# A change to a kernel

A Trainium2 kernel in raw Bass. Each change is traced through the code before it is run; then its result is given, and at the end why.

## The inputs

From the reference program:

~~~python
kernel_name = 'mk_seq_postln_d1_jaxref_r4_95c1f3'
~~~

The reference program's inputs, by name, type and shape:

~~~text
L0_attn_x: float32 [8, 1024, 256]
L0_attn_w_q: float32 [256, 256]
L0_attn_s_q: float32 []
L0_attn_b_q: float32 [256]
L0_attn_w_k: float32 [256, 256]
L0_attn_s_k: float32 []
L0_attn_b_k: float32 [256]
L0_attn_w_v: float32 [256, 256]
L0_attn_s_v: float32 []
L0_attn_b_v: float32 [256]
L0_attn_w_o: float32 [256, 256]
L0_attn_s_o: float32 []
L0_attn_b_o: float32 [256]
L0_ffn_w_gate: float32 [704, 256]
L0_ffn_w_up: float32 [704, 256]
L0_ffn_w_down: float32 [256, 704]
~~~

## The kernel

This version passes the check below. Parts that the changes do not touch are left out, as marked.

~~~python
import itertools
import math
from contextlib import ExitStack
from dataclasses import dataclass
from typing import Callable
import concourse.bass as bass
from concourse import mybir
F32 = mybir.dt.float32
F32R = mybir.dt.float32r
BF16 = mybir.dt.bfloat16
ALU = mybir.AluOpType
ACT = mybir.ActivationFunctionType
AX = mybir.AxisListType
P = 128
BANK = 512
NB, S, H = 8, 1024, 256
T = NB * S
NH, D = 16, 16
I = 704
BLK = 16
# ... lines 21 to 65 left out
class At:
    def __init__(self, r, k, unroll):
        self.r, self.k, self.u = r, k, unroll
    def plus(self, d):
        return At(self.r, self.k + d, self.u)
    def lin(self, a, c=0):
        return a * self.k + c if self.r is None else self.r * (a * self.u) + (a * self.k + c)
    def slot(self, n):
        return self.k % n
    def turn(self, n, a, c=0):
        if self.r is None:
            return a * (self.k // n) + c
        return self.r * (a * (self.u // n)) + (a * (self.k // n) + c)
    def ok(self, n):
        return self.r is not None or 0 <= self.k < n
# ... lines 81 to 89 left out
def wait(eng, sem, n):
    if isinstance(n, int):
        if n > 0:
            eng.wait_ge(sem, n)
    else:
        assert n.min_val > 0
        eng.wait_ge(sem, n)
# ... lines 97 to 110 left out
class MaximaOut:
    def __init__(self, turned_rows, mrow, turned, parted, arrived):
        self.turned_rows, self.mrow, self.turned, self.parted, self.arrived = turned_rows, mrow, turned, parted, arrived
    def turn(self, nc, dve, negmax, i):
        wait(dve, self.parted, i.lin(2))
        nc.vector.transpose(self.turned_rows[:, :], negmax[:, i.slot(RING)]).then_inc(self.turned, 1)
    def part(self, nc, pool, i):
        pool.wait_ge(self.turned, i.lin(1, 1))
        wait(pool, self.arrived, i.lin(ARRIVED))
        nc.gpsimd.tensor_copy(self.mrow[:, 0], self.turned_rows[:, :]).then_inc(self.parted, 1)
        pool.wait_ge(self.parted, i.lin(2, 1))
        nc.gpsimd.tensor_tensor(self.mrow[:, 1], self.turned_rows[:, :], self.mrow[:, 0].bitcast(F32),
                                ALU.subtract).then_inc(self.parted, 1)
# ... lines 124 to 131 left out
def build(nc, x, w_q, s_q, b_q, w_k, s_k, b_k, w_v, s_v, b_v, w_o, s_o, b_o, w_gate, w_up, w_down, out):
    x_tok = x.rearrange("b s h -> (b s) h")
    out_tok = out.rearrange("b s h -> (b s) h")
    qk_dram = nc.dram_tensor("qk_parts", [2, 2, NB, H, S], F32, kind="Internal").ap()
    ctx_dram = nc.dram_tensor("ctx_raw", [NG, P, T], F32, kind="Internal").ap()
    rden_dram = nc.dram_tensor("rden", [NH, T], F32, kind="Internal").ap()
    ready_dram = nc.dram_tensor("ready", [READY, P, 2 * HC * 2 * P], F32, kind="Internal").ap()
    with ExitStack() as ctx:
        sb = lambda name, shape, dt=F32: ctx.enter_context(nc.sbuf_tensor(name, shape, dt))
        sem = lambda name: ctx.enter_context(nc.semaphore(name))
        local = lambda inner: lambda name, shape, dt=F32: inner.enter_context(nc.sbuf_tensor(name, shape, dt))
        ps = ctx.enter_context(nc.psum_tensor("ps", [P, 8, BANK], F32))
# ... lines 144 to 148 left out
        amax_w = sb("amax_w", [P, 3, 8 * H // BLK])
        rcp_w = sb("rcp_w", [P, 3, 8 * H // BLK])
# ... lines 151 to 196 left out
        with ExitStack() as inner:
            second = attend(nc, local(inner), sem, room, qk_dram, vals, ctx_dram, rden_dram, ps, ident,
# ... lines 199 to 202 left out
        with nc.Block() as block:
            @block.sync
            def _(sp):
                first.sync(sp)
                second.sync(sp)
                third.sync(sp, range(TILES_RUN))
            @block.gpsimd
            def _(pool):
                first.gpsimd(pool)
                second.gpsimd(pool)
                third.gpsimd(pool, range(TILES_RUN))
            @block.tensor
            def _(pe):
                first.tensor(pe)
                second.tensor(pe)
                third.tensor(pe, range(FILL, TILES_RUN))
            @block.scalar
            def _(act):
                first.scalar(act)
                second.scalar(act)
                third.scalar(act, range(FILL, TILES_RUN))
            @block.vector
            def _(dve):
                first.vector(dve)
                second.vector(dve)
                third.vector(dve, range(FILL, TILES_RUN))
def project(nc, sb, sem, x_tok, ws, ss, bs, ffn_ws, amax_w, rcp_w, scales_done, qk_dram, vals, ps, ident, wT, s_all, b_col, b_row, numbers, weights_in,
# ... lines 230 to 290 left out
    def sync(sp):
# ... lines 292 to 308 left out
        def stage_weights(job):
            if job is None:
                return
            wait(sp, scales_done, 3 * job)
# ... lines 313 to 316 left out
        for i in chunks():
# ... lines 318 to 321 left out
            for m in range(4):
                sp.wait_ge(qk_split, i.lin(4, m + 1))
                half = qk_dram[m // 2].rearrange("t b (c p) n -> b c p t n", p=P)
                half = half[bass.ds(i.turn(2, 1), 1), m % 2, :, :, i.slot(2) * C:(i.slot(2) + 1) * C]
# ... lines 326 to 352 left out
    def tensor(pe):
# ... lines 354 to 362 left out
        def transpose_x(i):
            pe.wait_ge(x_in[i.slot(2)], i.turn(2, 16, 16))
            wait(pe, xT_ready, i.lin(1))
# ... lines 366 to 370 left out
        def max_unit(i, k):
# ... lines 372 to 377 left out
            wait(pe, max_read, u)
# ... lines 379 to 384 left out
        def queries_and_keys(i, m):
            wait(pe, qk_float, i.lin(4, m - 1))
# ... lines 387 to 395 left out
        def values(i, j):
            if j % 2 == 0:
                wait(pe, v_ready, i.lin(2, j // 2 - 1))
# ... lines 399 to 409 left out
        for i in chunks():
            if i.k == 1:
                weights_by_input(3)
            if 0 < i.k < NCH - 1:
                transpose_x(i.plus(1))
# ... lines 415 to 419 left out
            if i.k == 0:
                queries_and_keys(i, 1)
                transpose_x(i.plus(1))
# ... lines 423 to 441 left out
    def scalar(act):
        def copy_xT(i):
            act.wait_ge(xT_psum, i.lin(1, 1))
            if i.plus(2).ok(NCH):
                load_chunk(act, i.plus(2))
            wait(act, v_psum, i.lin(2, -2))
# ... lines 448 to 454 left out
        def copy_qk(i, m):
            act.wait_ge(qk_psum, i.lin(4, m + 1))
            wait(act, qk_split, i.lin(4, m - 1))
# ... lines 458 to 467 left out
        for i in chunks():
            if i.k == 1:
                copy_weights(3)
            if 0 < i.k < NCH - 1:
                copy_xT(i.plus(1))
            wait(act, qk_stored[i.slot(2)], i.turn(2, 64))
# ... lines 474 to 477 left out
            if i.k == 0:
                copy_xT(i.plus(1))
# ... lines 480 to 482 left out
    def vector(dve):
# ... lines 484 to 491 left out
        def whole_max(group, tiles, done):
            whole, first, second = (a.rearrange("p (h t) -> p h t", t=S // P)[:, :, 0:tiles]
                                    for a in (negmax[:, group], halfmax[:, group, 0], halfmax[:, group, 1]))
            dve.wait_ge(max_read, done)
            nc.vector.tensor_tensor(whole, first, second, ALU.min).then_inc(max_whole, 1)
        def split_x(i):
            dve.wait_ge(xT_ready, i.lin(1, 1))
            nc.vector.tensor_tensor(xl[:, i.slot(2)], xT[:, i.slot(2)], xh[:, i.slot(2)].bitcast(F32),
                                    ALU.subtract).then_inc(x_split, 1)
        def split_weights(m):
            dve.wait_ge(wT_ready, m + 1)
            nc.vector.tensor_tensor(wqk[:, 1, m], ps[:, w_bank(m), :].rearrange("p (c o) -> p c o", c=HC),
                                    wqk[:, 0, m].bitcast(F32), ALU.subtract).then_inc(w_split, 1)
        def split_qk(i, m):
            p = parts[:, i.slot(2), m]
            dve.wait_ge(qk_float, i.lin(4, m + 1))
            nc.vector.tensor_tensor(p[:, 1], qf[:, m % 2], p[:, 0].bitcast(F32),
                                    ALU.subtract).then_inc(qk_split, 1)
        def weight_scales(job):
            if job is None:
                return
            w = staged(job).rearrange("p (n e) -> p n e", e=BLK)
# ... lines 514 to 518 left out
            nc.vector.tensor_scalar(amax_w[0:np_, job, 0:nb], amax_w[0:np_, job, 0:nb], 1.0 / 6.0, 1e-12,
                                    ALU.mult, ALU.max).then_inc(scales_done, 1)
            dve.wait_ge(scales_done, 3 * job + 2)
            nc.vector.reciprocal(rcp_w[0:np_, job, 0:nb], amax_w[0:np_, job, 0:nb]).then_inc(scales_done, 1)
        def values(i, n):
            dve.wait_ge(v_psum, i.lin(2, n + 1))
            for j in (2 * n, 2 * n + 1):
                last = nc.vector.scalar_tensor_tensor(
# ... lines 527 to 529 left out
                    op0=ALU.mult, op1=ALU.add)
# ... lines 531 to 534 left out
        for i in chunks():
            if i.k == TURN:
                dve.wait_ge(max_whole, 1)
                maxima_out.turn(nc, dve, negmax, At(None, 0, RING))
            take_max(i, 0)
            if 0 < i.k < NCH - 1:
                split_x(i.plus(1))
# ... lines 542 to 544 left out
            if i.k == 0:
                split_x(i.plus(1))
# ... lines 547 to 558 left out
            weight_scales(scale_job(i.plus(-1)))
        whole_max(1, LEAD // GH, MU + LEAD)
    return Programs(sync, gpsimd, tensor, scalar, vector)
def ffn_weight_jobs(wgu, wd):
    np_ = wgu.shape[0]
    return [(wgu[:, 0].rearrange("p j (n e) -> p (j n) e", e=BLK), np_, 8 * H // BLK),
            (wgu[:, 1].rearrange("p j (n e) -> p (j n) e", e=BLK), np_, 8 * H // BLK),
            (wd[:, :, :].rearrange("p c (n e) -> p (c n) e", e=BLK), P, HC * I // BLK)]
# ... lines 567 to 576 left out
def load_raw(sp, p, x_tok, ctx_dram, rden_dram, dst, loaded):
# ... lines 578 to 580 left out
    for c in range(HC):
        sp.dma_start(dst[:, 0, c], raw[c, :, :, tokens]).then_inc(loaded, 16)
        sp.dma_start(dst[:, 2, c], rden[c, :, tokens].unsqueeze(1).to_broadcast([NH // HC, D, 2 * P])
# ... lines 584 to 602 left out
def attend(nc, sb, sem, room, qk_dram, vals, ctx_dram, rden_dram, ps, ident, ffn_ws, amax_w, rcp_w,
# ... lines 604 to 655 left out
    def maxima(i, s):
        if s < ST - AHEAD:
            return i.plus(1), 2 * (s + AHEAD)
        return i.plus(2), 2 * (s - (ST - AHEAD))
    def sync(sp):
        projections_done(sp)
        def store(i, qh):
# ... lines 663 to 666 left out
            if qh == 0:
                wait(sp, rden_stored, i.lin(16 * QH))
            sp.dma_start(sums[:, qh], craw[D:P:AV, qh, :].rearrange("h (s n) -> h s n", s=SB)
                         ).then_inc(craw_stored[qh], 16)
        def load_passing(p):
# ... lines 672 to 675 left out
            wait(sp, passing_stored, 16 * p)
# ... lines 677 to 681 left out
        for i in groups():
            if i.ok(NGR - 2):
                wait(sp, pv_done, i.lin(ST))
                load_stacks(sp, i.plus(2), qk_dram, qs, ks, stack_in)
# ... lines 686 to 689 left out
            if i.plus(-1).ok(NGR):
                store_rden(sp, i.plus(-1), rden_dram, sums, rden_ready, rden_stored)
            if i.plus(-NG - 1).ok(READY):
                store_passing(i.k - NG - 1)
            if i.ok(NGR):
                store(i, 0)
            if i.plus(-NG).ok(READY):
                load_passing(i.k - NG)
            if i.ok(NGR - 1):
                maxima_out.into_stack(sp, qs, i.plus(1))
# ... lines 700 to 703 left out
            if i.ok(NGR):
                store(i, 1)
    def tensor(pe):
        def max_due(i, u):
            if u == 0:
                pe.wait_ge(stack_in[i.slot(RING)], i.turn(RING, LOADS, LOADS))
            wait(pe, max_read, item[i.k, u] - 1)
# ... lines 711 to 717 left out
        def score_tile(i, s, n):
# ... lines 719 to 721 left out
            wait(pe, prob_ready, i.lin(ST * GH, scores_due(i, s, n)))
# ... lines 723 to 744 left out
        def values(i, s, half):
            qh, kt = divmod(s, KT)
            cols = slice(half * BANK // 2, (half + 1) * BANK // 2)
            if half == 0:
                pe.wait_ge(prob_ready, i.lin(ST * GH, (s + 1) * GH))
                if kt == 0:
                    wait(pe, craw_ready, i.lin(QH, qh))
# ... lines 752 to 760 left out
        def weights_across(n):
# ... lines 762 to 767 left out
            if piece == 0:
                wait(pe, wt_split, u)
# ... lines 770 to 775 left out
        for i in groups():
            for s in range(ST - 1 if i.k < 0 else 0, ST):
                ahead = (i.plus(1), 0) if s == ST - 1 else (i, s + 1)
                ahead = ahead if ahead[0].ok(NGR) else None
                j, u = maxima(i, s)
                j = j if j.ok(NGR) and i.k >= 0 else None
                max_and_scores(j, u, ahead, 0)
                before = (i, s - 1) if s else (i.plus(-1), ST - 1)
# ... lines 784 to 794 left out
                if before[0].ok(NGR):
                    values(*before, 0)
                max_and_scores(j, u + 1, ahead, 2)
                if before[0].ok(NGR):
# ... lines 799 to 801 left out
    def scalar(act):
        def exps(i, s, tiles):
            wait(act, pv_done, i.lin(ST, s - (PR - 1)))
# ... lines 805 to 809 left out
        def copy_values(i, qh):
            act.wait_ge(pv_done, i.lin(ST, (qh + 1) * KT))
            wait(act, craw_stored[qh], i.lin(32))
            nc.scalar.activation(craw[:, qh], ps[:, PV, :], ACT.Copy).then_inc(craw_ready, 1)
        for i in groups():
            for s in range(ST):
                j, t = (i.plus(1), 0) if s == ST - 1 else (i, s + 1)
                before, qh = (i, s // KT - 1) if s else (i.plus(-1), QH - 1)
                if j.ok(NGR):
                    exps(j, t, range(0, GH - 1))
                if s % KT == 0 and before.ok(NGR):
                    copy_values(before, qh)
                if j.ok(NGR):
# ... lines 823 to 829 left out
    def vector(dve):
        def weights_across(u):
# ... lines 832 to 838 left out
            nc.vector.tensor_tensor(low, across, high.bitcast(F32), ALU.subtract).then_inc(wt_split, 1)
        for i in groups():
            if i.k < 0:
                continue
            for s in range(ST):
# ... lines 844 to 846 left out
                if s == 4 and i.plus(-1).ok(NGR):
                    invert_sums(nc, dve, i.plus(-1), sums, craw_stored, rden_ready)
                j, first = maxima(i, s)
                for u in (first, first + 1):
                    if j.ok(NGR):
# ... lines 852 to 856 left out
                    if s == ST - AHEAD and u == 0 and i.ok(NGR - 1):
                        dve.wait_ge(max_read, item[i.k + 1, MU - 1] + 1)
                        maxima_out.turn(nc, dve, negmax, i.plus(1))
        fill.vector(dve, range(FILL))
    def gpsimd(pool):
# ... lines 862 to 869 left out
        def pass_pair(p):
            pool.wait_ge(passing_in, 80 * (p + 1))
            nc.gpsimd.tensor_tensor(passing[:, 0], passing[:, 0], passing[:, 2],
                                    ALU.mult).then_inc(passing_ready, 1)
# ... lines 874 to 879 left out
            if 0 <= group[0] - 2 - NG < READY:
                pass_pair(group[0] - 2 - NG)
        next_maxima()
        projections_done(pool)
        pool.wait_ge(scales_done, 9)
        for job in range(3):
            pool.wait_ge(ffn_w_in[job], 16)
        for job, half in itertools.product(range(3), range(2)):
            w, np_, nb = ffn_weight_jobs(wgu, wd)[job]
            nb = nb // 2
            blocks = slice(half * nb, (half + 1) * nb)
            w = w[:, blocks]
            norm, mag, tmp = (f[0:np_, 0:nb * BLK].rearrange("p (n e) -> p n e", e=BLK) for f in fq)
            rcp = rcp_w[0:np_, job, blocks].unsqueeze(2).to_broadcast([np_, nb, BLK])
            scale = amax_w[0:np_, job, blocks].unsqueeze(2).to_broadcast([np_, nb, BLK])
            link(nc.gpsimd.tensor_tensor(norm, w, rcp, ALU.mult))
            link(nc.gpsimd.tensor_scalar(w, norm, 0.0, 2.0, ALU.is_gt, ALU.mult))
            link(nc.gpsimd.tensor_tensor(norm, norm, norm, ALU.mult))
            for m, (mid, gain) in enumerate(MIDS):
                dst = mag if m == 0 else tmp
                link(nc.gpsimd.tensor_scalar(dst, norm, mid * mid, gain, ALU.is_gt, ALU.mult))
                if m:
                    link(nc.gpsimd.tensor_tensor(mag, mag, tmp, ALU.add))
            link(nc.gpsimd.tensor_tensor(w, w, mag, ALU.mult))
            link(nc.gpsimd.tensor_tensor(w, w, mag, ALU.subtract))
            link(nc.gpsimd.tensor_tensor(w, w, scale, ALU.mult))
        assert n[0] == FQ_STEPS
        while group[0] < NGR:
            next_maxima()
    return Programs(sync, gpsimd, tensor, scalar, vector)
def feed_buffers(sb):
    IC = (I + P - 1) // P
    NBX, NBH = H // BLK, I // BLK
    stats = sb("stats", [P, 2, 6])
    mv = sb("mv", [P, 3, 2])
    rstd = sb("rstd", [P, 3, 2])
    centre = sb("centre", [P, 2, 2])
    bend_of_x = sb("bend_of_x", [P, H])
    bend_of_h = sb("bend_of_h", [P, I])
    xm = sb("xm", [P, H], BF16)
    xqT = sb("xqT", [P, 2, HC, P], F32R)
    blocks = sb("blocks", [P, 2, 3, NBH + NBX])
    hm = sb("hm", [P, 2, I], BF16)
    hg = sb("hg", [P, I])
    hq = sb("hq", [P, I])
    hT = sb("hT", [P, IC, P])
    fin = sb("fin", [P, 2, H])
    return stats, mv, rstd, centre, bend_of_x, bend_of_h, xm, xqT, blocks, hm, hg, hq, hT, fin
def feed(nc, sem, room, first_room, buffers, x_tok, ctx_dram, rden_dram, out_tok, ps, ident, wT, s_all, b_row, wguT, wd, wdT,
         wt_psum, wt_ready, wt_split, numbers, sums, craw_ready, craw_stored, rden_ready, rden_stored,
         ready_dram, pairs, pair_in, passing_stored):
    NT = T // P
    IC = (I + P - 1) // P
    DN, WO, HT, GU = (0, 7), 1, 2, 4
    U = 7
    NBX, NBH = H // BLK, I // BLK
    RDEN_IN, RDEN_OUT = 6, 8
    RAW = 2 * READY
    def takes(room):
        taken = [0]
        def take(*shape):
            at = taken[0]
            taken[0] = at + math.prod(shape)
            part = room[:, at:taken[0]]
            return part if len(shape) == 1 else part.rearrange("p (a b) -> p a b", a=shape[0])
        return take
    take = takes(first_room)
    (stats, mv, rstd, centre, bend_of_x, bend_of_h, xm, xqT, blocks, hm, hg, hq, hT, fin) = buffers
    hs, xs = blocks[:, :, :, 0:NBH], blocks[:, :, :, NBH:NBH + NBX]
    grids = [0]
    y = take(H)
    x1 = take(U, H)
    xn = take(H)
    xg = take(H)
    xq = take(H)
    take = takes(room)
    sg = take(I)
    h = take(I)
    hn = take(2, I)
    z = take(2, H)
    names = ("xb_ready ctx_ready wo_psum wo_used mv1_ready rstd1_ready "
             "x1_ready xsum_ready xgrid_ready xq_ready xt_psum xqT_high xqT_ready xn_ready xm_ready xbend_ready hn_ready hm_ready hbend_ready gate_psum up_psum silu_ready h_made "
             "hsum_ready hgrid_ready hq_ready hT_psum hT_ready dn_read dn_psum z_used mv2_ready rstd2_ready fin_ready "
             "stats1_ready stats2_ready grid_chain pow1_chain pow2_chain shift1_chain shift2_chain").split()
    sems = {name: sem(name) for name in names}
    stored = [sem(f"stored{j}") for j in range(2)]
    second = lambda t: 1 + t.slot(2)
    x_across = ps[:, HT + 1, H:2 * H]
    def due(eng, name, n):
        wait(eng, sems[name], min(n, NT) if isinstance(n, int) else n)
    def each(ks):
        return (At(None, k, U) for k in ks)
    def sync(sp, ks):
        def load(t):
            p = t.k // 2
            due(sp, "wo_used", t.lin(1, 2 - 2 * PAIRS))
            if p < READY:
                if p == PAIRS:
                    sp.wait_ge(passing_stored, 16 * (READY - 1))
                if p == READY - 1:
                    sp.wait_ge(passing_stored, 16 * READY)
                load_ready(sp, p, ready_dram, pairs, pair_in)
            else:
                if p == READY:
                    for qh in range(QH):
                        sp.wait_ge(craw_stored[qh], 32 * NGR)
                    sp.wait_ge(rden_stored, 16 * QH * NGR)
                load_raw(sp, p, x_tok, ctx_dram, rden_dram, pairs[:, p % PAIRS], pair_in[p % PAIRS])
        for i in each(ks):
            if i.k == RDEN_OUT:
                store_rden(sp, At(None, NGR - 1, U), rden_dram, sums, rden_ready, rden_stored)
            t = i.plus(2 * (PAIRS - 1))
            if i.k % 2 == 0 and i.k > 0 and t.ok(NT):
                load(t)
            t = i.plus(-9)
            if t.ok(NT):
                due(sp, "fin_ready", t.lin(1, 1))
                sp.dma_start(out_tok[bass.ds(t.lin(P), P), :], fin[:, t.slot(2)]
                             ).then_inc(stored[t.slot(2)], 16)
        for j in range(2):
            sp.wait_ge(stored[j], 16 * (NT // 2))
    def part_of(t, c):
        return slice(0, P) if c < IC - 1 else slice(t.slot(2) * HALF, (t.slot(2) + 1) * HALF)
    def across(t, c):
        if c < IC - 1:
            return slice(0, P), slice(c * P, (c + 1) * P)
        return slice(0, part_of(t, c).stop), slice(I - part_of(t, c).stop, I)
    def tensor(pe, ks, cs=range(HC)):
        def output_projection(t):
            pair, half = t.k // 2, t.k % 2
            if 0 in cs:
                if t.k < RAW:
                    pe.wait_ge(pair_in[pair % PAIRS], pair_loads(pair))
                else:
                    pe.wait_ge(sems["ctx_ready"], t.k - RAW + 1)
                due(pe, "wo_used", t.lin(1))
            for c in cs:
                last = nc.tensor.matmul(ps[:, WO, 0:H], pairs[:, pair % PAIRS, 0, c, half * P:(half + 1) * P], wT[:, 1, c, :],
                                        start=c == 0, stop=c == HC - 1)
            if HC - 1 in cs:
                last.then_inc(sems["wo_psum"], 1)
        def gate_and_up(t):
            due(pe, "xqT_ready", t.lin(1, 1))
            due(pe, "h_made", t.lin(1))
            for n0 in range(0, 2 * I, BANK):
                n1 = min(n0 + BANK, 2 * I)
                for n, (a, b) in enumerate(PRODUCTS):
                    for c in range(HC):
                        last = nc.tensor.matmul(ps[:, GU + n0 // BANK, 0:n1 - n0], xqT[:, a, c, :],
                                                wguT[:, b, c, n0:n1], start=n == 0 and c == 0,
                                                stop=n == len(PRODUCTS) - 1 and c == HC - 1)
                if n0 < I <= n1:
                    last.then_inc(sems["gate_psum"], 1)
            last.then_inc(sems["up_psum"], 1)
        def h_by_width(t):
            due(pe, "hq_ready", t.lin(1, 1))
            for c in (4, 5, 0, 1, 2, 3):
                rows, columns = across(t, c)
                last = nc.tensor.transpose(ps[rows, HT + c // 4, (c % 4) * P:(c % 4 + 1) * P],
                                           hq[:, columns], ident[:, :])
                if c in (3, IC - 1):
                    last.then_inc(sems["hT_psum"], 1)
        def wd_across(n):
            pe.wait_ge(wt_ready, 2 * HC + n)
            for c in (2 * n, 2 * n + 1):
                for tile in range(1 if c < IC - 1 else 2):
                    rows, columns = across(At(None, tile, U), c)
                    if tile == 1:
                        pe.wait_ge(craw_ready, QH * NGR)
                    for o in range(HC):
                        last = nc.tensor.transpose(
                            ps[rows, DN[tile], (c % 2) * H + o * P:(c % 2) * H + (o + 1) * P],
                            wd[:, o, columns], ident[:, :])
            last.then_inc(wt_psum, 1)
        def down(t):
            due(pe, "z_used", t.lin(1, -1))
            if t.k == 0:
                pe.wait_ge(wt_ready, 2 * HC + IC // 2)
            for c in (4, 0, 1, 2, 3):
                if c in (4, 0):
                    pe.wait_ge(sems["hT_ready"], t.lin(2, 1 if c == 4 else 2))
# ... lines 1061 to 1069 stand in the diff
        def x1_by_width(t):
            due(pe, "xq_ready", t.lin(1, 1))
            due(pe, "xqT_ready", t.lin(1))
            wait(pe, sems["hT_ready"], min(t.lin(2, 1 - 2 * 3), 2 * NT))
            for c in range(HC):
                last = nc.tensor.transpose(x_across[:, c * P:(c + 1) * P], xq[:, c * P:(c + 1) * P],
                                           ident[:, :])
            last.then_inc(sems["xt_psum"], 1)
        for i in each(ks):
            if i.k == FILL:
                pe.wait_ge(wt_split, 2 * HC)
            for lag, stage in ((1, output_projection), (3, x1_by_width), (6, down), (3, gate_and_up), (5, h_by_width)):
                if lag == 6 and 0 <= i.k - FILL < IC // 2:
                    wd_across(i.k - FILL)
                if i.plus(-lag).ok(NT):
                    stage(i.plus(-lag))
    def scalar(act, ks, lags=range(10)):
        def shift(t, n, at, chain):
            link = Chain(act, sems[chain], 2, t)
            link(nc.scalar.activation(centre[:, n, 0:1], mv[:, at, 0:1], ACT.Copy, scale=-1.0))
# ... lines 1090 to 1095 stand in the diff
            nc.scalar.activation(fin[:, t.slot(2)], z[:, t.slot(2)], ACT.Identity, bias=centre[:, 1, 1:2],
                                 scale=rstd[:, second(t), 1:2]).then_inc(sems["fin_ready"], 1)
        def x1_normal(t):
            due(act, "rstd1_ready", t.lin(1, 1))
            shift(t, 0, 0, "shift1_chain")
            due(act, "z_used", t.lin(1, 1 - U))
            nc.scalar.activation(x1[:, t.slot(U)], y[:, :], ACT.Identity, bias=centre[:, 0, 1:2],
                                 scale=rstd[:, 0, 1:2]).then_inc(sems["x1_ready"], 1)
        def silu(t):
            due(act, "gate_psum", t.lin(1, 1))
            due(act, "h_made", t.lin(1))
            gate = ps[:, GU:GU + 3, :].rearrange("p b n -> p (b n)")[:, 0:I]
            nc.scalar.activation(sg[:, :], gate, ACT.Silu).then_inc(sems["silu_ready"], 1)
        def copy_hT(t):
            act.wait_ge(sems["hT_psum"], t.lin(2, 1))
            due(act, "dn_read", t.lin(1))
            if t.slot(2) == 0:
                due(act, "dn_psum", t.lin(1))
            rows = part_of(t, IC - 1)
            nc.scalar.activation(hT[:, 4, :], ps[:, HT + 1, 0:P], ACT.Copy)
            nc.scalar.activation(hT[rows, 5, :], ps[rows, HT + 1, P:2 * P],
                                 ACT.Copy).then_inc(sems["hT_ready"], 1)
            act.wait_ge(sems["hT_psum"], t.lin(2, 2))
            nc.scalar.activation(hT[:, 0:4, :].rearrange("p c n -> p (c n)"), ps[:, HT, :],
                                 ACT.Copy).then_inc(sems["hT_ready"], 1)
        def bend_x(t):
            due(act, "xn_ready", t.lin(1, 1))
            nc.scalar.activation(bend_of_x[:, :], xn[:, :], ACT.Square,
                                 scale=BEND).then_inc(sems["xbend_ready"], 1)
            due(act, "xbend_ready", t.lin(1, 1))
            due(act, "xgrid_ready", t.lin(1))
            nc.scalar.activation(xm[:, :], bend_of_x[:, :], ACT.Identity,
                                 bias=numbers[:, 3:4]).then_inc(sems["xm_ready"], 1)
        def bend_h(t):
            n = t.slot(2)
            due(act, "hn_ready", t.lin(1, 1))
            nc.scalar.activation(bend_of_h[:, :], hn[:, n], ACT.Square,
                                 scale=BEND).then_inc(sems["hbend_ready"], 1)
            due(act, "hbend_ready", t.lin(1, 1))
            due(act, "hgrid_ready", t.lin(1, -1))
            nc.scalar.activation(hm[:, n], bend_of_h[:, :], ACT.Identity,
                                 bias=numbers[:, 3:4]).then_inc(sems["hm_ready"], 1)
        def copy_wd(n):
            act.wait_ge(wt_psum, 2 * HC + n + 1)
            whole = min(2, IC - 1 - 2 * n)
            last = nc.scalar.activation(wdT[:, 2 * n:2 * n + whole, :],
                                        ps[:, DN[0], 0:whole * H].rearrange("p (c o) -> p c o", o=H), ACT.Copy)
            for tile in range(0 if whole == 2 else 2):
                rows = part_of(At(None, tile, U), IC - 1)
                last = nc.scalar.activation(wdT[rows, IC - 1, :], ps[rows, DN[tile], H:2 * H], ACT.Copy)
            last.then_inc(wt_ready, 1)
        def copy_xqT(t):
            due(act, "xt_psum", t.lin(1, 1))
            due(act, "up_psum", t.lin(1))
            nc.scalar.activation(xqT[:, 0].rearrange("p c n -> p (c n)"), x_across,
                                 ACT.Copy).then_inc(sems["xqT_high"], 1)
        for i in each(ks):
            for lag, stage in ((3, copy_xqT), (9, output), (2, bend_x), (4, bend_h), (3, silu), (1, x1_normal),
                               (5, copy_hT)):
                if lag in lags and i.plus(-lag).ok(NT):
                    stage(i.plus(-lag))
                if lag == 3 and stage is copy_xqT and 0 <= i.k - FILL < IC // 2:
                    copy_wd(i.k - FILL)
    def vector(dve, ks):
        by = lambda a: a.rearrange("p (n e) -> p n e", e=BLK)
        def link(ins):
            grids[0] += 1
            ins.then_inc(sems["grid_chain"], 1)
        def scale(top, scales):
            dve.wait_ge(sems["grid_chain"], grids[0])
            link(nc.vector.scalar_tensor_tensor(out=scales, in0=top, scalar=1.0 / 6.0,
                                                in1=numbers[:, 2:3].to_broadcast([P, top.shape[1]]), op0=ALU.mult,
                                                op1=ALU.max))
        def invert(scales, inverse):
            dve.wait_ge(sems["grid_chain"], grids[0])
            link(nc.vector.reciprocal(inverse, scales))
        class Grid:
            def __init__(self, t, src, blocks, norm, magic):
                self.t, self.src, self.blocks, self.norm, self.magic = t, src, blocks, norm, magic
            def top(self):
                link(nc.vector.tensor_reduce(self.blocks[:, 0], by(self.src), AX.X, ALU.max,
                                             apply_absolute_value=True))
            def divide(self):
                dve.wait_ge(sems["grid_chain"], grids[0])
                n = self.blocks.shape[2]
                return nc.vector.scalar_tensor_tensor(
                    out=by(self.norm), in0=by(self.src), scalar=NUDGE,
                    in1=self.blocks[:, 2].unsqueeze(2).to_broadcast([P, n, BLK]), op0=ALU.mult,
                    op1=ALU.mult)
            def add(self, bent):
                due(dve, bent, self.t.lin(1, 1))
                return nc.vector.tensor_tensor(self.norm, self.norm, self.magic, ALU.add)
        for i in each(ks):
            if i.k == RDEN_IN:
                invert_sums(nc, dve, At(None, NGR - 1, U), sums, craw_stored, rden_ready)
            t1, t2, t3, t4, t7 = (i.plus(-lag) for lag in (1, 2, 3, 4, 7))
            on1, on2, on3, on4, on7 = (t.ok(NT) for t in (t1, t2, t3, t4, t7))
            gx = Grid(t2, x1[:, t2.slot(U)], xs[:, t2.slot(2)], xn[:, :], xm[:, :])
            n4 = t4.slot(2)
            gh = Grid(t4, h[:, :], hs[:, n4], hn[:, n4], hm[:, n4])
            if on4:
                due(dve, "h_made", t4.lin(1, 1))
                due(dve, "hq_ready", t4.lin(1, -1))
                gh.top()
            if on2:
                due(dve, "x1_ready", t2.lin(1, 1))
                due(dve, "xq_ready", t2.lin(1, -1))
                gx.top()
            if on1:
                due(dve, "wo_psum", t1.lin(1, 1))
                pair, half = t1.k // 2, t1.k % 2
                if t1.k < RAW:
                    dve.wait_ge(pair_in[pair % PAIRS], pair_loads(pair))
                else:
                    dve.wait_ge(sems["xb_ready"], t1.k - RAW + 1)
                due(dve, "x1_ready", t1.lin(1))
                nc.vector.scalar_tensor_tensor(out=y[:, :], in0=ps[:, WO, 0:H], scalar=s_all[:, 3:4],
                                               in1=pairs[:, pair % PAIRS, 1, half], op0=ALU.mult,
                                               op1=ALU.add).then_inc(sems["wo_used"], 1)
            if on3:
                due(dve, "xqT_high", t3.lin(1, 1))
                nc.vector.tensor_tensor(xqT[:, 1].rearrange("p c n -> p (c n)"), x_across,
                                        xqT[:, 0].rearrange("p c n -> p (c n)").bitcast(F32),
                                        ALU.subtract).then_inc(sems["xqT_ready"], 1)
            if on2 or on4:
                which = slice(0 if on4 else NBH, NBH + NBX if on2 else NBH)
                tops, scales, inverses = (blocks[:, i.slot(2), n, which] for n in range(3))
                scale(tops, scales)
                invert(scales, inverses)
            if on2:
                gx.divide().then_inc(sems["xn_ready"], 1)
            if on4:
                gh.divide().then_inc(sems["hn_ready"], 1)
            if on1:
                due(dve, "wo_used", t1.lin(1, 1))
                nc.vector.bn_stats(stats[:, 0], y[:, :]).then_inc(sems["stats1_ready"], 1)
                due(dve, "stats1_ready", t1.lin(1, 1))
                due(dve, "rstd1_ready", t1.lin(1))
                nc.vector.bn_aggr(mv[:, 0], stats[:, 0]).then_inc(sems["mv1_ready"], 1)
            if on2:
                gx.add("xm_ready").then_inc(sems["xsum_ready"], 1)
                due(dve, "xsum_ready", t2.lin(1, 1))
                due(dve, "xq_ready", t2.lin(1))
                nc.vector.tensor_tensor(xg[:, :], xn[:, :], xm[:, :],
                                        ALU.subtract).then_inc(sems["xgrid_ready"], 1)
            if on7:
                due(dve, "dn_psum", t7.lin(1, 1))
                due(dve, "fin_ready", t7.lin(1, -1))
                nc.vector.tensor_tensor(z[:, t7.slot(2)], ps[:, DN[t7.slot(2)], 0:H], x1[:, t7.slot(U)],
                                        ALU.add).then_inc(sems["z_used"], 1)
                due(dve, "z_used", t7.lin(1, 1))
# ... lines 1247 to 1252 stand in the diff
                up = ps[:, GU:GU + 3, :].rearrange("p b n -> p (b n)")[:, I:2 * I]
                nc.vector.tensor_tensor(h[:, :], sg[:, :], up, ALU.mult).then_inc(sems["h_made"], 1)
            if on7:
# ... lines 1256 to 1261 stand in the diff
            link(nc.gpsimd.tensor_tensor(rstd[:, n, 0:1], mv[:, n, 1:2], numbers[:, 0:1], ALU.add))
            nc.gpsimd.tensor_tensor(rstd[:, n, 1:2], rstd[:, n, 0:1], numbers[:, 1:2],
                                    ALU.pow).then_inc(sems[name], 1)
            link.close()
        for i in each(ks):
            if RAW <= i.k < NT:
                pair, half = i.k // 2, i.k % 2
                pool.wait_ge(pair_in[pair % PAIRS], pair_loads(pair))
                raw, rcp = (pairs[:, pair % PAIRS, part, :, half * P:(half + 1) * P] for part in (0, 2))
                nc.gpsimd.tensor_tensor(raw, raw, rcp, ALU.mult).then_inc(sems["ctx_ready"], 1)
                with_b = pairs[:, pair % PAIRS, 1, half]
                nc.gpsimd.tensor_tensor(with_b, with_b, b_row[:, 1], ALU.add).then_inc(sems["xb_ready"], 1)
            t = i.plus(-1)
            if t.ok(NT):
                due(pool, "mv1_ready", t.lin(1, 1))
                due(pool, "x1_ready", t.lin(1))
                power(t, 0, "pow1_chain", "rstd1_ready")
            t = i.plus(-2)
            if t.ok(NT):
                due(pool, "xgrid_ready", t.lin(1, 1))
                due(pool, "xt_psum", t.lin(1))
                nc.gpsimd.tensor_tensor(xq[:, :].rearrange("p (n e) -> p n e", e=BLK),
                                        xg[:, :].rearrange("p (n e) -> p n e", e=BLK),
# ... lines 1285 to 1291 stand in the diff
                due(pool, "hgrid_ready", t.lin(1, 1))
                wait(pool, sems["hT_psum"], t.lin(2))
                nc.gpsimd.tensor_tensor(hq[:, :].rearrange("p (n e) -> p n e", e=BLK),
                                        hg[:, :].rearrange("p (n e) -> p n e", e=BLK),
                                        hs[:, t.slot(2), 1].unsqueeze(2).to_broadcast([P, NBH, BLK]),
                                        ALU.mult).then_inc(sems["hq_ready"], 1)
            t = i.plus(-7)
            if t.ok(NT):
                due(pool, "mv2_ready", t.lin(1, 1))
                due(pool, "fin_ready", t.lin(1, -1))
                power(t, second(t), "pow2_chain", "rstd2_ready")
    return Programs(sync, gpsimd, tensor, scalar, vector)
_INS = ["x", "w_q", "s_q", "b_q", "w_k", "s_k", "b_k", "w_v", "s_v", "b_v", "w_o", "s_o", "b_o"]
def kernel(**inputs):
    import numpy as _np
    import concourse.bacc as _bacc
    from concourse import mybir as _mybir
    from concourse.bass_utils import run_bass_kernel_spmd as _run
    names = ["L0_attn_" + n for n in _INS] + ["L0_ffn_w_gate", "L0_ffn_w_up", "L0_ffn_w_down"]
    nc = _bacc.Bacc("TRN2", target_bir_lowering=False, num_devices=1)
    arrays, args = {}, []
    for name in names:
        a = _np.ascontiguousarray(inputs[name])
        if a.ndim == 0:
            a = a.reshape(1)
        arrays[f"in_{name}_dram"] = a
        args.append(nc.dram_tensor(f"in_{name}_dram", a.shape, _mybir.dt.from_np(a.dtype), kind="ExternalInput").ap())
    args.append(nc.dram_tensor("out_0_dram", (NB, S, H), F32, kind="ExternalOutput").ap())
    build(nc, *args)
    r = _run(nc, [arrays], core_ids=[0])
    return r.results[0]["out_0_dram"]
~~~

## The check

Each version is built for the chip and then run in the instruction-level simulator with its race detector on. The run must end, and the outputs must be finite and agree with the reference within bounds. A version can fail by a data race, a semaphore race, a deadlock, NaN or inf, wrong values, a read of memory that it has not written, or a refusal by the build. The simulator fills memory that was never written with NaN and refuses most reads of bytes that still belong to an earlier tile. The race detector takes semaphore waits and drains, with what follows from them, as order. Queue order serves between TensorE's matmuls and transposes, except in the row-tile case below; on another engine it does not order a compute instruction's write after an earlier compute instruction's read, whatever the distance. It also counts as data races, when nothing orders them, two engines on one PSUM bank and 32-partition quadrant, reads included; two matmuls from different row tiles of one tiling mode into one bank and quadrant; and two Pool instructions in which different Q7 cores both read or both write the same 16 partitions, the cores being counted from each operand's start partition. A wait on an engine's compute instruction covers its earlier compute instructions. Most reads of SBUF or PSUM bytes last written under another tensor's name are refused, padding included.

## Change 1, to the kernel above

~~~diff
--- before.py
+++ after.py
@@ -1061,9 +1061,9 @@
                 last = nc.tensor.matmul(ps[:, DN[t.slot(2)], 0:H], hT[:, c, :], wdT[:, c, :],
                                         start=c == 4, stop=False)
             last.then_inc(sems["dn_read"], 1)
-            if t.slot(2) == 0:
+            if t.slot(2) == 0 and t.k < NT - 2:
                 return
-            for tile in (t.plus(-1), t):
+            for tile in (t.plus(-1), t) if t.k < NT - 2 else (t,):
                 rows = part_of(tile, IC - 1)
                 nc.tensor.matmul(ps[:, DN[tile.slot(2)], 0:H], hT[rows, IC - 1, :], wdT[rows, IC - 1, :],
                                  start=False, stop=True).then_inc(sems["dn_psum"], 1)
@@ -1090,6 +1090,8 @@
             link(nc.scalar.activation(centre[:, n, 1:2], centre[:, n, 0:1], ACT.Copy, scale=rstd[:, at, 1:2]))
             link.close()
         def output(t):
+            if t.k == NT - 1:
+                return
             due(act, "rstd2_ready", t.lin(1, 1))
             shift(t, 1, second(t), "shift2_chain")
             wait(act, stored[t.slot(2)], t.turn(2, 16))
@@ -1247,6 +1249,14 @@
                 nc.vector.bn_stats(stats[:, 1], z[:, t7.slot(2)]).then_inc(sems["stats2_ready"], 1)
             if on4:
                 gh.add("hm_ready").then_inc(sems["hsum_ready"], 1)
+            if t4.k == NT - 1:
+                due(dve, "hsum_ready", t4.lin(1, 1))
+                due(dve, "hq_ready", t4.lin(1))
+                nc.vector.tensor_tensor(hg[:, :], hn[:, n4], hm[:, n4], ALU.subtract).then_inc(sems["hgrid_ready"], 1)
+                due(dve, "hgrid_ready", t4.lin(1, 1))
+                wait(dve, sems["hT_psum"], t4.lin(2))
+                nc.vector.tensor_tensor(by(hq[:, :]), by(hg[:, :]), hs[:, n4, 1].unsqueeze(2).to_broadcast([P, NBH, BLK]),
+                                        ALU.mult).then_inc(sems["hq_ready"], 1)
             if on3:
                 due(dve, "silu_ready", t3.lin(1, 1))
                 due(dve, "up_psum", t3.lin(1, 1))
@@ -1256,6 +1266,11 @@
                 due(dve, "stats2_ready", t7.lin(1, 1))
                 due(dve, "fin_ready", t7.lin(1, -1))
                 nc.vector.bn_aggr(mv[:, second(t7)], stats[:, 1]).then_inc(sems["mv2_ready"], 1)
+            if t7.k == NT - 1:
+                due(dve, "rstd2_ready", t7.lin(1, 1))
+                wait(dve, stored[t7.slot(2)], t7.turn(2, 16))
+                nc.vector.tensor_scalar(fin[:, t7.slot(2)], z[:, t7.slot(2)], mv[:, second(t7), 0:1],
+                                        rstd[:, second(t7), 1:2], ALU.subtract, ALU.mult).then_inc(sems["fin_ready"], 1)
     def gpsimd(pool, ks):
         def power(t, n, chain, name):
             link = Chain(pool, sems[chain], 1, t)
@@ -1285,7 +1300,7 @@
                                         xs[:, t.slot(2), 1].unsqueeze(2).to_broadcast([P, NBX, BLK]),
                                         ALU.mult).then_inc(sems["xq_ready"], 1)
             t = i.plus(-4)
-            if t.ok(NT):
+            if t.ok(NT - 1):
                 due(pool, "hsum_ready", t.lin(1, 1))
                 nc.gpsimd.tensor_tensor(hg[:, :], hn[:, t.slot(2)], hm[:, t.slot(2)],
                                         ALU.subtract).then_inc(sems["hgrid_ready"], 1)
~~~

### Trace

1. The hunks in order. NT = 8192/128 = 64, IC = 6, and DN = (0, 7).
   - `down`: for t = 62 and 63 the chunk-5 matmul is run for that tile alone. Touches PSUM banks 0 and 7, `hT[rows, 5]`, `dn_psum`.
   - `output` (ACT): returns for t = 63, so ACT gives `fin_ready` 63 increments instead of 64.
   - DVE, t4 = 63 (i = 67): writes `hg` and `hq`, increments `hgrid_ready` and `hq_ready`, waits on `hsum_ready`, `hq_ready`, `hgrid_ready`, `hT_psum`.
   - DVE, t7 = 63 (i = 70): writes `fin[:, 1]` by a `tensor_scalar`, increments `fin_ready`, waits on `rstd2_ready` and `stored[1]`.
   - Pool: the h grid stage runs only while `t.ok(NT - 1)`, that is for t up to 62.

2. `down`, counts. A middle pair, t = 30 and 31: 30 returns, 31 issues the chunk-5 matmuls of 30 and 31, so `dn_psum` becomes 32. After t = 61 it is 62. Now t = 62 does not return and adds one (63), and t = 63 adds one (64). DVE's `due(dve, "dn_psum", t7.lin(1, 1))` asks for 63 at tile 62 and 64 at tile 63. Both are reached, each by the tile it names.

3. `down`, data. Does tile 62's early chunk-5 matmul read `hT[0:HALF, 5]` after ACT wrote it? At c = 4 the wait is `hT_ready` >= 2*62+1 = 125. That increment is attached to the activation that writes `hT[rows, 5, :]`, so the wait covers those bytes. Tile 63's copy writes the other rows of chunk 5, and its `hT[:, 4]` and `hT[:, 0:4]` writes wait for `dn_read` >= 63. No tile 64 overwrites tile 62's rows.

4. `down`, PSUM. Tile 62 accumulates in bank 0: five full-height matmuls, the first with `start=c == 4`, then the partial one. Tile 63 does the same in bank 7. The two partial row tiles thus write different banks, and a partial after full-height matmuls in one bank is not a pair of row tiles of one tiling mode. Bank 0 was last read for tile 60; `due(pe, "z_used", t.lin(1, -1))` asks 61 at t = 62, which is z(60) done. DVE reads bank 0 for tile 62 only at `dn_psum` >= 63. No bank conflict appears, and no other group's start clears the bits between.

5. DVE h block at i = 67, semaphores. `hgrid_ready` and `hq_ready` now have two incrementing engines. Can DVE's 64th overtake Pool's 63rd? DVE first waits `due(dve, "hq_ready", t4.lin(1))` = 63. Pool reaches 63 only when its tile-62 `hq` multiply completes, and that instruction was issued after Pool's own `hgrid_ready` 63 increment and behind the wait `hgrid_ready` >= 63. Both 64th increments therefore follow both 63rd ones. This handover is ordered.

6. DVE h block, data. `hg` is overwritten after Pool's read of it (`hq_ready` 63). `hq` is overwritten after `hT_psum` >= 126, so PE's transposes of tile 62 are done. `hn` and `hm` are read after `hsum_ready` 64, DVE's own add. `hs[:, n4, 1]` was made by `scale` at i = 67, and `invert` waits for `grid_chain` at that count, so the scales are visible. The Trainium skill's Vector page warns that a Vector read after a Vector write is not safe by queue order alone; `due(dve, "hgrid_ready", t4.lin(1, 1))` = 64 stands between the subtract and the multiply. Both SBUF inputs start at partition 0.

7. Could that block deadlock? It waits for `hT_psum` 126, which PE gives in `h_by_width(62)` at i = 67, after `down(61)`. `down(61)` needs `z_used` >= 60, which is z(59) at DVE i = 66, and `hT_ready` 124 from ACT at i = 66. `h_by_width(62)` needs `hq_ready` 63 from Pool at i = 66. None depends on DVE work after the new block.

8. DVE output block at i = 70, operands. `z`, `mv[:, 2, 0:1]` and `rstd[:, 2, 1:2]` are all F32; the two pointer scalars share a dtype. (z - mean) * rstd equals the ACT form with bias -mean*rstd. `rstd2_ready` >= 64 follows Pool's wait for `mv2_ready` 64, so both scalars exist. `z` was waited on by `z_used` 64. `fin[:, 1]` is free once `stored[1]` >= 16*31 = 496, the store of tile 61. These reads and writes hold.

9. The same question as in step 5, for `fin_ready`: does DVE's increment for tile 63 follow ACT's for tile 62? The waits before it on DVE are:
   - `due(dve, "fin_ready", t7.lin(1, -1))` = 62, so outputs of tiles 0 to 61 only;
   - `rstd2_ready` >= 64, where Pool waited `mv2_ready` 64 and `due(pool, "fin_ready", t.lin(1, -1))` = 62 again;
   - `stored[1]` >= 496, which shows tile 61 stored, hence `fin_ready` 62.
   
   None asks for 63.

10. Could another chain carry the order? `dn_psum` 64 comes from `down(63)` at PE i = 69, which needs ACT's `copy_hT(63)` at i = 68. ACT's `output(62)` is at i = 71, later on its queue, behind nothing DVE has waited for. `output(62)` needs `rstd2_ready` 63, two `shift` activations, `stored[0]` 496, then the final activation. DVE's tile-63 write needs only `rstd2_ready` 64. The two increments are unordered.

11. The consequence: SP's `due(sp, "fin_ready", t.lin(1, 1))` for tile 62 waits for 63. With 62 from ACT, the 63rd may be ACT's `output(62)` or DVE's tile 63. In the second case SP would start storing `fin[:, 0]` while ACT had not finished it. Before the change all 64 increments came from ACT, whose completions the count followed in order. The wait for 64 at tile 63 needs all of them and is sound.

12. Remaining: Pool's `t.ok(NT - 1)` stops at 62, matching the DVE takeover. `output(63)` returns before its chain, and no later tile uses `shift2_chain`. Progress at the end holds: DVE and ACT wait on nothing that needs each other's last output.

13. Weighing: the fault is the `fin_ready` wait at 63, which two unordered increments from two engines can meet. Timing may well let ACT finish first, so values may come out right, but the order is absent on any schedule and a semaphore check should see it. The possible early read of `fin[:, 0]` is the data side of the same fault and ranks after it. The forecast is a semaphore race.

Verdict before the run: it fails with a semaphore race (chance of passing: 6 in 100).

### Result

The version failed with a semaphore race.

~~~text
SemaphoreRace: DVE (I-32408) increments semaphore 187:fin_ready from 63 to 64 and is not ordered after SP (I-1731)'s wait for it >= 63, which can be met by Activation (I-27108) (incremented it to 63) and also by this update: on hardware the wait may pass after either.
~~~

## Trying a fix

Steps 9 to 11 found this fault. ACT (I-27108) is `output(62)`, DVE (I-32408) the tile-63 `tensor_scalar`, SP (I-1731) the `fin_ready` wait for 63. DVE waits only for 62; a wait for 63 must precede its increment. Steps 2 and 5 clear the other counts.

~~~diff
--- before.py
+++ after.py
@@ -1269,4 +1269,5 @@
             if t7.k == NT - 1:
                 due(dve, "rstd2_ready", t7.lin(1, 1))
+                due(dve, "fin_ready", t7.lin(1))
                 wait(dve, stored[t7.slot(2)], t7.turn(2, 16))
                 nc.vector.tensor_scalar(fin[:, t7.slot(2)], z[:, t7.slot(2)], mv[:, second(t7), 0:1],
~~~

At tile 63 the new wait asks for 63, which only ACT's outputs of tiles 0 to 62 can supply. DVE's increment then follows the increments that SP's wait counts. The new risk is a deadlock: `output(62)` needs `rstd2_ready` 63 and `stored[0]` 496, both reachable from earlier DVE work, so no cycle appears. A second hidden fault remains possible, but the `hgrid_ready`, `hq_ready` and `dn_psum` counts recount as ordered. Chance of passing: 92 in 100.

The patched version passed the check.

The pass confirms that the wait for 63 orders DVE's `fin_ready` increment after `output(62)`; the patched version was not run on a chip. The patch cures the fault and keeps the whole change. It gives up the overlap of DVE's tile-63 `tensor_scalar` with `output(62)`, since the wait holds the write to `fin[:, 1]` as well as the increment. A semaphore of its own for that last output would spare that. No hunk was tested alone. A wait for 63 was not the only way: an increment of DVE ordered after SP's wait for 63 would have been safe too.

## Why change 1 failed

The deciding rule: an increment that a wait did not count is safe when it is ordered after that wait or after the increments that the wait counted, and DVE's was neither. Before the change ACT's queue order gave that order.

The Trainium skill's page "Trainium Architecture — The Big Picture" says engines synchronize only through semaphores, so a chip could store stale bytes of `fin[:, 0]` too. It is exposed only if DVE overtakes `output(62)`, which the code leaves open.

The trace in hindsight. The forecast was right, by the real cause. Steps 9 and 10 decided it, and step 11 named the very wait.

Step 10 is loose in two places: `output(62)` does lie behind `output(61)`, which DVE has awaited through `fin_ready` 62, and DVE's write needs not only `rstd2_ready` 64 but also `stored[1]` 496, as step 9 lists. The counts hold on recount: `stored[1]` 496 is 31 stores, the last being tile 61's; `second(63)` is 2; `hT_ready` 125 and 124 are right.

The patched version keeps the early chunk-5 matmul, the DVE h block and the shared `hgrid_ready` and `hq_ready`. Its pass agrees, for this check, with what steps 2 to 8 and 12 found safe. The early read of `fin[:, 0]`, the data side in step 13, is gone there. The deciding steps rest on printed lines; the type of `z`, cut from `room` (step 8), and the value of `HALF` (step 3) stand in left-out lines.

To carry over. When a turn of a counted job moves to another engine, list every wait on its semaphore. For each wait that does not count the new engine's increment, check that this increment is ordered, directly or through a chain, after that wait or after the increments that it counted. Here DVE's wait for 63 on `hq_ready` gave that order, and its wait on `fin_ready` stopped one short (62).
